# Extending the lookup-first bank order to four pairs and rotating the steady-state loops of the tensor, vector and scalar engines

A Trainium2 kernel in raw Bass, reviewed for correctness before it was run.

## The reference

~~~python
import numpy as np
import jax
import jax.numpy as jnp
def _softmax(x, axis=-1):
    return jax.nn.softmax(x, axis=axis)
def _gelu(x):
    return jax.nn.gelu(x, approximate=True)
def _silu(x):
    return jax.nn.silu(x)
def _sigmoid(x):
    return jax.nn.sigmoid(x)
def _layernorm(x, axis=-1, eps=1e-05):
    m = jnp.mean(x, axis=axis, keepdims=True)
    v = jnp.var(x, axis=axis, keepdims=True)
    return (x - m) / jnp.sqrt(v + eps)
def _scatter_add(tgt, idx, src, axis=0):
    return tgt.at[idx].add(src)
def _segment_sum(src, seg, n):
    return jax.ops.segment_sum(src, seg, n)
kernel_name = 'mk_dlrm_tower_d1_rec_r8_f699b3'
def setup_inputs(seed: int=0):
    np.random.seed(seed)
    _w = jnp.asarray
    def _rec_inputs():
        import jax
        import jax.numpy as jnp
        _tk = jax.random.key(seed)
        dense_ctx = jax.random.normal(jax.random.fold_in(_tk, 190), (2048, 16), jnp.float32)
        ids = jnp.stack([jax.random.randint(jax.random.fold_in(_tk, 200 + f), (2048,), 0, v, jnp.int32) for f, v in enumerate([125000, 12500, 12500, 1000, 12500, 1000, 12500, 1000, 1000, 12500, 1250, 1000, 12500, 1000, 1000, 1000, 1250, 12500, 1250, 12500, 12500, 1250, 1000, 1000, 1000, 1000, 1000])], axis=1)
        tbl_0 = 0.05 * jax.random.normal(jax.random.fold_in(_tk, 500 + 0), (125000, 128), jnp.float32)
        tbl_1 = 0.05 * jax.random.normal(jax.random.fold_in(_tk, 500 + 1), (12500, 128), jnp.float32)
        tbl_2 = 0.05 * jax.random.normal(jax.random.fold_in(_tk, 500 + 2), (12500, 128), jnp.float32)
        tbl_3 = 0.05 * jax.random.normal(jax.random.fold_in(_tk, 500 + 3), (1000, 128), jnp.float32)
        tbl_4 = 0.05 * jax.random.normal(jax.random.fold_in(_tk, 500 + 4), (12500, 128), jnp.float32)
        tbl_5 = 0.05 * jax.random.normal(jax.random.fold_in(_tk, 500 + 5), (1000, 128), jnp.float32)
        tbl_6 = 0.05 * jax.random.normal(jax.random.fold_in(_tk, 500 + 6), (12500, 128), jnp.float32)
        tbl_7 = 0.05 * jax.random.normal(jax.random.fold_in(_tk, 500 + 7), (1000, 128), jnp.float32)
        tbl_8 = 0.05 * jax.random.normal(jax.random.fold_in(_tk, 500 + 8), (1000, 128), jnp.float32)
        tbl_9 = 0.05 * jax.random.normal(jax.random.fold_in(_tk, 500 + 9), (12500, 128), jnp.float32)
        tbl_10 = 0.05 * jax.random.normal(jax.random.fold_in(_tk, 500 + 10), (1250, 128), jnp.float32)
        tbl_11 = 0.05 * jax.random.normal(jax.random.fold_in(_tk, 500 + 11), (1000, 128), jnp.float32)
        tbl_12 = 0.05 * jax.random.normal(jax.random.fold_in(_tk, 500 + 12), (12500, 128), jnp.float32)
        tbl_13 = 0.05 * jax.random.normal(jax.random.fold_in(_tk, 500 + 13), (1000, 128), jnp.float32)
        tbl_14 = 0.05 * jax.random.normal(jax.random.fold_in(_tk, 500 + 14), (1000, 128), jnp.float32)
        tbl_15 = 0.05 * jax.random.normal(jax.random.fold_in(_tk, 500 + 15), (1000, 128), jnp.float32)
        tbl_16 = 0.05 * jax.random.normal(jax.random.fold_in(_tk, 500 + 16), (1250, 128), jnp.float32)
        tbl_17 = 0.05 * jax.random.normal(jax.random.fold_in(_tk, 500 + 17), (12500, 128), jnp.float32)
        tbl_18 = 0.05 * jax.random.normal(jax.random.fold_in(_tk, 500 + 18), (1250, 128), jnp.float32)
        tbl_19 = 0.05 * jax.random.normal(jax.random.fold_in(_tk, 500 + 19), (12500, 128), jnp.float32)
        tbl_20 = 0.05 * jax.random.normal(jax.random.fold_in(_tk, 500 + 20), (12500, 128), jnp.float32)
        tbl_21 = 0.05 * jax.random.normal(jax.random.fold_in(_tk, 500 + 21), (1250, 128), jnp.float32)
        tbl_22 = 0.05 * jax.random.normal(jax.random.fold_in(_tk, 500 + 22), (1000, 128), jnp.float32)
        tbl_23 = 0.05 * jax.random.normal(jax.random.fold_in(_tk, 500 + 23), (1000, 128), jnp.float32)
        tbl_24 = 0.05 * jax.random.normal(jax.random.fold_in(_tk, 500 + 24), (1000, 128), jnp.float32)
        tbl_25 = 0.05 * jax.random.normal(jax.random.fold_in(_tk, 500 + 25), (1000, 128), jnp.float32)
        tbl_26 = 0.05 * jax.random.normal(jax.random.fold_in(_tk, 500 + 26), (1000, 128), jnp.float32)
        _rk = jax.random.fold_in(_tk, 7)
        W_top1 = 0.0521996 * jax.random.normal(jax.random.fold_in(_tk, 801), (367, 512), jnp.float32)
        W_top2 = 0.0441942 * jax.random.normal(jax.random.fold_in(_tk, 802), (512, 256), jnp.float32)
        W_top3 = 0.0625 * jax.random.normal(jax.random.fold_in(_tk, 803), (256, 1), jnp.float32)
        b_top1 = jnp.zeros((512,), jnp.float32)
        b_top2 = jnp.zeros((256,), jnp.float32)
        return (dense_ctx, ids, tbl_0, tbl_1, tbl_2, tbl_3, tbl_4, tbl_5, tbl_6, tbl_7, tbl_8, tbl_9, tbl_10, tbl_11, tbl_12, tbl_13, tbl_14, tbl_15, tbl_16, tbl_17, tbl_18, tbl_19, tbl_20, tbl_21, tbl_22, tbl_23, tbl_24, tbl_25, tbl_26, W_top1, b_top1, W_top2, b_top2, W_top3)
    dense_ctx, ids, tbl_0, tbl_1, tbl_2, tbl_3, tbl_4, tbl_5, tbl_6, tbl_7, tbl_8, tbl_9, tbl_10, tbl_11, tbl_12, tbl_13, tbl_14, tbl_15, tbl_16, tbl_17, tbl_18, tbl_19, tbl_20, tbl_21, tbl_22, tbl_23, tbl_24, tbl_25, tbl_26, W_top1, b_top1, W_top2, b_top2, W_top3 = _rec_inputs()
    def _L0_rec_setup():
        import jax, jax.numpy as jnp
        import numpy as np
        NUM_FEATURES = 27
        EMBED_DIM = 128
        BATCH = 4096
        key = jax.random.key(seed)
        inputs = jax.random.normal(key, (BATCH, NUM_FEATURES, EMBED_DIM), dtype=jnp.float32)
        return {'inputs': inputs}
    _L0_rec_all = _L0_rec_setup()
    _L0_rec_in = {k: v for k, v in _L0_rec_all.items() if k in ()}
    del _L0_rec_all
    return {'dense_ctx': dense_ctx, 'ids': ids, 'tbl_0': tbl_0, 'tbl_1': tbl_1, 'tbl_2': tbl_2, 'tbl_3': tbl_3, 'tbl_4': tbl_4, 'tbl_5': tbl_5, 'tbl_6': tbl_6, 'tbl_7': tbl_7, 'tbl_8': tbl_8, 'tbl_9': tbl_9, 'tbl_10': tbl_10, 'tbl_11': tbl_11, 'tbl_12': tbl_12, 'tbl_13': tbl_13, 'tbl_14': tbl_14, 'tbl_15': tbl_15, 'tbl_16': tbl_16, 'tbl_17': tbl_17, 'tbl_18': tbl_18, 'tbl_19': tbl_19, 'tbl_20': tbl_20, 'tbl_21': tbl_21, 'tbl_22': tbl_22, 'tbl_23': tbl_23, 'tbl_24': tbl_24, 'tbl_25': tbl_25, 'tbl_26': tbl_26, 'W_top1': W_top1, 'b_top1': b_top1, 'W_top2': W_top2, 'b_top2': b_top2, 'W_top3': W_top3}
def reference(dense_ctx, ids, tbl_0, tbl_1, tbl_2, tbl_3, tbl_4, tbl_5, tbl_6, tbl_7, tbl_8, tbl_9, tbl_10, tbl_11, tbl_12, tbl_13, tbl_14, tbl_15, tbl_16, tbl_17, tbl_18, tbl_19, tbl_20, tbl_21, tbl_22, tbl_23, tbl_24, tbl_25, tbl_26, W_top1, b_top1, W_top2, b_top2, W_top3):
    import jax
    import jax.numpy as jnp
    def _L0_rec_ref(inputs):
        import jax, jax.numpy as jnp
        import numpy as np
        NUM_FEATURES = 27
        EMBED_DIM = 128
        BATCH = 4096
        interactions = jnp.einsum('bnd,bmd->bnm', inputs, inputs)
        n = inputs.shape[1]
        i, j = jnp.triu_indices(n, k=1)
        return interactions[:, i, j]
    e = jnp.stack([tbl_0[ids[:, 0]], tbl_1[ids[:, 1]], tbl_2[ids[:, 2]], tbl_3[ids[:, 3]], tbl_4[ids[:, 4]], tbl_5[ids[:, 5]], tbl_6[ids[:, 6]], tbl_7[ids[:, 7]], tbl_8[ids[:, 8]], tbl_9[ids[:, 9]], tbl_10[ids[:, 10]], tbl_11[ids[:, 11]], tbl_12[ids[:, 12]], tbl_13[ids[:, 13]], tbl_14[ids[:, 14]], tbl_15[ids[:, 15]], tbl_16[ids[:, 16]], tbl_17[ids[:, 17]], tbl_18[ids[:, 18]], tbl_19[ids[:, 19]], tbl_20[ids[:, 20]], tbl_21[ids[:, 21]], tbl_22[ids[:, 22]], tbl_23[ids[:, 23]], tbl_24[ids[:, 24]], tbl_25[ids[:, 25]], tbl_26[ids[:, 26]]], axis=1)
    z = _L0_rec_ref(e)
    z = z.reshape(z.shape[0], -1)
    h = jnp.concatenate([z, dense_ctx], axis=1)
    h = jnp.maximum(h @ W_top1 + b_top1, 0.0)
    h = jnp.maximum(h @ W_top2 + b_top2, 0.0)
    y = h @ W_top3
    return y
_drawn_inputs = setup_inputs
def setup_inputs(seed=0):
    import zlib
    import numpy as np
    out = dict(_drawn_inputs(seed))
    spreads = {'b_top1': (0.0, 0.1), 'b_top2': (0.0, 0.1)}
    factors = {}
    for name, (base, spread) in spreads.items():
        noise = np.random.default_rng([zlib.crc32(name.encode()), seed]).standard_normal(out[name].shape)
        drawn = base * np.exp(spread * noise) if base else spread * noise
        out[name] = jnp.asarray(drawn.astype(out[name].dtype))
    for name, factor in factors.items():
        out[name] = (out[name] * factor).astype(out[name].dtype)
    return out
~~~

## The kernel before

This version passed the check below.

~~~python
from contextlib import ExitStack
import numpy as np
import concourse.bass as bass
from concourse import mybir
F32 = mybir.dt.float32
F32R = mybir.dt.float32r
I32 = mybir.dt.int32
ALU = mybir.AluOpType
ACT = mybir.ActivationFunctionType
P = 128
QUAD = 32
NQ = P // QUAD
BATCH = 2048
NF = 27
DIM = 128
DENSE = 16
HID1, HID2 = 512, 256
TILES = 2
PAIR = TILES * P
PAIRS = BATCH // PAIR
VOCAB_ONEHOT = 1000
ROWS = 125
ROWS_PER = VOCAB_ONEHOT // ROWS
ONEHOT = [3, 5, 7, 8, 11, 13, 14]
GATHERED = [f for f in range(NF) if f not in ONEHOT]
NG, NO = len(GATHERED), len(ONEHOT)
SLOT_FEATURE = GATHERED + ONEHOT
GROUP = NF // 3
BETWEEN, WITHIN = GROUP, GROUP - 1
STEPS = -(-(BETWEEN + WITHIN + 1) // NQ)
DENSE_COLUMN = BETWEEN + WITHIN
GRAMS = PAIR // NQ
PER_BANK = 4
GRAM_BATCHES = GRAMS // PER_BANK
GRAM_BANKS = 2
GCOLS = NQ * NF
TR_PER_BANK = 4
EMB_BANKS = 3
M1, M2 = HID1 // P, HID2 // P
MLP_CHUNKS = M1 + M2 + 1
ONEHOT_RING = 4
TAKES_OF_FOLD = (9, 18, 27, 36, 37, 38, 46, 47, 54)
def emb_order(first_pairs):
    lookups = [(None, k, 1) for k in range(NO)]
    turned = [[(t, f, min(TR_PER_BANK, NG - f)) for f in range(0, NG, TR_PER_BANK)] for t in range(TILES)]
    if first_pairs:
        return lookups + turned[0] + turned[1]
    order = []
    while turned[0]:
        order += turned[0][:2] + lookups[:1]
        del turned[0][:2], lookups[:1]
    return order + lookups + turned[1]
EMB_ORDER = emb_order(False)
FIRST_ORDER = emb_order(True)
EMB_BATCHES = len(EMB_ORDER)
EMB_FIRST = EMB_BATCHES - -(-NG // TR_PER_BANK)
def before(n, banks, batches):
    return n - banks + 1 if n >= banks else max(range(n, batches, banks)) + 1 - batches
def order_of(p):
    return FIRST_ORDER if isinstance(p, int) and p < 2 else EMB_ORDER
def is_early(p, n):
    return order_of(p)[n][0] == 0
def banks_of_kind(p, n, early):
    return sum(is_early(p, m) == early for m in range(n))
def banks_until_looked_up(p, k):
    return 1 + order_of(p).index((None, k, 1))
def banks_until_transposed(p, tile):
    return 1 + max(n for n, (t, _, _) in enumerate(order_of(p)) if t == tile)
def fold_copies():
    rounds = []
    for rows, between, within in ((3, 0, 2), (2, 2, 1), (1, 1, 0)):
        copies = []
        for first, count, group in ((0, BETWEEN, between), (BETWEEN, WITHIN, within)):
            for k in range(NQ):
                n = len(range(k, count, NQ))
                quad, step = (first + k) % NQ, (first + k) // NQ
                copies.append((quad, step, n, rows * GROUP, group * GROUP + k))
        rounds.append(copies)
    return rounds
def folded_pairs():
    seen, out = set(), []
    for c in range(BETWEEN + WITHIN):
        for row in range(NF):
            g = row // GROUP
            other = ((g + 1) % 3) * GROUP + c if c < BETWEEN else g * GROUP + c - BETWEEN
            pair = frozenset((row, other))
            if row != other and pair not in seen:
                seen.add(pair)
                out.append((c, row, other))
    assert len(out) == NF * (NF - 1) // 2
    return out
def build(nc, dense_t, ids_rows, ids_onehot, gathered_tables, onehot_tables, w1, w2, w3, b1, b2, out):
    with ExitStack() as ctx:
        def sb(name, shape, dt=F32):
            return ctx.enter_context(nc.sbuf_tensor(name, shape, dt))
        def sem(name):
            return ctx.enter_context(nc.semaphore(name))
        idx = sb("idx", [P, 2, TILES * NG], I32)
        ids_b = sb("ids_b", [P, NO, PAIR], I32)
        rows = sb("rows", [P, TILES, NG, DIM])
        emb = sb("emb", [P, TILES, P, QUAD])
        gram = sb("gram", [P, GRAM_BATCHES, PER_BANK * GCOLS])
        folded = sb("folded", [P, 2, STEPS, PAIR])
        table_hi = sb("table_hi", [P, NO, ROWS_PER, DIM], F32R)
        table_lo = sb("table_lo", [P, NO, ROWS_PER, DIM], F32R)
        onehot = sb("onehot", [P, ONEHOT_RING, ROWS_PER, PAIR], F32R)
        row_id_i = sb("row_id_i", [P, ROWS_PER], I32)
        ident = sb("ident", [P, P])
        w1_sb = sb("w1_sb", [P, STEPS, HID1])
        w2_sb = sb("w2_sb", [P, M1, HID2])
        w3_sb = sb("w3_sb", [P, M2])
        b1_sb = sb("b1_sb", [P, M1])
        b2_sb = sb("b2_sb", [P, M2])
        h1 = sb("h1", [P, M1, PAIR])
        h2 = sb("h2", [P, M2, PAIR])
        y = sb("y", [1, 2, PAIR])
        spaces = [gram[:, :, :].rearrange("p a b -> p (a b)"), folded[:, :, :, :].rearrange("p a b c -> p (a b c)")]
        part = ROWS_PER * DIM
        stages = [space[0:ROWS, k:k + part] for space in spaces for k in range(0, space.shape[1] - part + 1, part)]
        gram_ps = [ctx.enter_context(nc.psum_tensor(f"gram_ps{i}", [P, 512], F32)) for i in range(GRAM_BANKS)]
        emb_ps = [ctx.enter_context(nc.psum_tensor(f"emb_ps{i}", [P, 512], F32)) for i in range(EMB_BANKS)]
        row_id = ctx.enter_context(nc.psum_tensor("row_id", [P, 512], F32))
        mlp_ps = [ctx.enter_context(nc.psum_tensor(f"mlp_ps{i}", [P, 512], F32)) for i in range(2)]
        idx_loaded = [sem(f"idx_loaded{i}") for i in range(2)]
        ids_b_loaded = sem("ids_b_loaded")
        dense_loaded = [sem(f"dense_loaded{i}") for i in range(2)]
        table_loaded = [sem(f"table_loaded{i}") for i in range(NO)]
        weights_loaded = sem("weights_loaded")
        gathered = [sem(f"gathered{i}") for i in range(TILES)]
        gather_begun = sem("gather_begun")
        ident_steps = sem("ident_steps")
        table_rounded = sem("table_rounded")
        table_split = sem("table_split")
        cleared = sem("cleared")
        onehot_ready = sem("onehot_ready")
        emb_ps_full = sem("emb_ps_full")
        early_taken = sem("early_taken")
        other_taken = sem("other_taken")
        gram_ps_full = sem("gram_ps_full")
        gram_ps_empty = sem("gram_ps_empty")
        folded_dve = sem("folded_dve")
        folded_act = sem("folded_act")
        mlp_full = sem("mlp_full")
        mlp_empty = sem("mlp_empty")
        y_stored = [sem(f"y_stored{i}") for i in range(2)]
        ROUNDS = fold_copies()
        NR = len(ROUNDS)
        LAST = PAIRS - 1
        LAST_MLP_CHUNKS = MLP_CHUNKS + M1
        BOTH = (0, TILES)
        def pair(i, c):
            return i * 2 + c, i + c // 2
        STARTED = 2
        def act_rounds_before(p, t=0):
            return (p * TILES + t) * NR if isinstance(p, int) and p < STARTED else (p + STARTED + t) * NR
        def dve_rounds_before(p, t=0):
            return (p * TILES + t) * NR if isinstance(p, int) and p < STARTED else (STARTED * TILES + t) * NR
        def dve_share(p, t):
            return NQ - 1 if t == 0 or p == LAST else NQ // 2
        def bank_taken(p, n):
            early = is_early(p, n)
            per_pair = banks_of_kind(p, EMB_BATCHES, early)
            return early_taken if early else other_taken, p * per_pair + banks_of_kind(p, n + 1, early)
        def bank_aps(p, n):
            t, first, size = order_of(p)[n]
            bank = emb_ps[n % EMB_BANKS]
            if t is None:
                return (emb[:, :, :, NG + first], bank[:, 0:PAIR].rearrange("d (t b) -> d t b", t=TILES))
            return (emb[:, t, :, first:first + size], bank[:, 0:size * P].rearrange("d (f b) -> d b f", f=size))
        def fold_aps(par, q, copy, t0, t1):
            quad, step, n, nrows, src = copy
            dst = folded[quad * QUAD:quad * QUAD + nrows, par, step:step + n, t0 * P:t1 * P].rearrange(
                "p n (b q) -> p n b q", q=NQ)[:, :, :, q]
            col = q * NF + src
            batches = GRAM_BATCHES // TILES
            products = gram[q * QUAD:q * QUAD + nrows, t0 * batches:t1 * batches, :].rearrange(
                "p a (b c) -> p c (a b)", c=GCOLS)
            return dst, products[:, col:col + NQ * (n - 1) + 1:NQ, :]
        block = ctx.enter_context(nc.Block())
        @block.sync
        def _(sp):
            def load_idx(p, par):
                for t in range(TILES):
                    sp.dma_start(idx[:, par, t * NG:(t + 1) * NG],
                                 ids_rows[bass.ds(p * TILES + t, 1), :, :].rearrange("o p f -> (o p) f")
                                 ).then_inc(idx_loaded[par], 16)
            def load_ids_b(p):
                sp.dma_start(ids_b[:], ids_onehot[:, bass.ds(p * PAIR, PAIR)].partition_broadcast(P)
                             ).then_inc(ids_b_loaded, 16)
            def load_dense(p, par):
                q, step = DENSE_COLUMN % NQ, DENSE_COLUMN // NQ
                sp.dma_start(folded[q * QUAD:q * QUAD + DENSE, par, step, :],
                             dense_t[:, bass.ds(p * PAIR, PAIR)]).then_inc(dense_loaded[par], 16)
            def next_ids_b(p):
                sp.wait_ge(onehot_ready, (p + 1) * NO)
                load_ids_b(p + 1)
            def next_idx(p, par):
                for t in range(TILES):
                    sp.wait_ge(gathered[t], (p + 1) * (16 * NG))
                load_idx(p + 2, par)
            def next_dense(p, par):
                sp.wait_ge(mlp_full, p * MLP_CHUNKS + M1)
                load_dense(p + 2, par)
            def store_y(p, par, chunks):
                sp.wait_ge(mlp_empty, p * MLP_CHUNKS + chunks)
                sp.dma_start(out[bass.ds(p * PAIR, PAIR), :].rearrange("n o -> o n"),
                             y[:, par, :]).then_inc(y_stored[par], 16)
            load_idx(0, 0)
            for n in range(NO):
                sp.dma_start(stages[n], onehot_tables[n].rearrange("(p j) d -> p (j d)", j=ROWS_PER)
                             ).then_inc(table_loaded[n], 16)
                if n == 0:
                    load_ids_b(0)
            load_idx(1, 1)
            for dst, src in ((w1_sb, w1), (w2_sb, w2), (w3_sb, w3), (b1_sb, b1), (b2_sb, b2)):
                sp.dma_start(dst[:], src).then_inc(weights_loaded, 16)
            sp.wait_ge(cleared, 3)
            load_dense(0, 0)
            load_dense(1, 1)
            next_ids_b(0)
            next_idx(0, 0)
            next_ids_b(1)
            next_idx(1, 1)
            next_dense(0, 0)
            with sp.Fori(1, PAIRS // 2 - 1) as i:
                for c in range(2):
                    p, _ = pair(i, c)
                    next_ids_b(p)
                    next_idx(p, c)
                    store_y(p - 2, c, MLP_CHUNKS)
                    next_dense(p - 1, (c - 1) % 2)
            next_ids_b(LAST - 1)
            store_y(LAST - 3, (LAST - 3) % 2, MLP_CHUNKS)
            next_dense(LAST - 2, (LAST - 2) % 2)
            store_y(LAST - 2, (LAST - 2) % 2, MLP_CHUNKS)
            store_y(LAST - 1, (LAST - 1) % 2, MLP_CHUNKS)
            store_y(LAST, LAST % 2, LAST_MLP_CHUNKS)
            for par in range(2):
                sp.wait_ge(y_stored[par], 16 * (PAIRS // 2))
        @block.gpsimd
        def _(pool):
            def gather(p, par, use):
                for t in range(TILES):
                    pool.wait_ge(idx_loaded[par], (use + 1) * (16 * TILES))
                    if not (isinstance(p, int) and p == 0):
                        pool.wait_ge(emb_ps_full, (p - 1) * EMB_BATCHES + banks_until_transposed(p - 1, t))
                    pool.sem_inc(gather_begun, 1)
                    for n in range(NG):
                        col = t * NG + n
                        pool.indirect_dma_start(
                            out=rows[:, t, n, :], out_offset=None, in_=gathered_tables[n],
                            in_offset=bass.IndirectOffsetOnAxis(ap=idx[:, par, col:col + 1], axis=0),
                        ).then_inc(gathered[t], 16)
            nc.gpsimd.memset(ident[:], 0.0).then_inc(ident_steps, 1)
            nc.gpsimd.iota(row_id_i[:], pattern=[[1, ROWS_PER]], base=0,
                           channel_multiplier=ROWS_PER).then_inc(ident_steps, 1)
            pool.wait_ge(ident_steps, 2)
            nc.gpsimd.affine_select(out=ident[:], in_=ident[:], compare_op=ALU.not_equal, fill=1.0,
                                    base=0, pattern=[[-1, P]], channel_multiplier=1).then_inc(ident_steps, 1)
            gather(0, 0, 0)
            gather(1, 1, 0)
            gather(2, 0, 1)
            with pool.Fori(1, PAIRS // 2 - 1) as i:
                for c in range(1, 3):
                    p, use = pair(i, c)
                    gather(p, c % 2, use)
            gather(LAST, LAST % 2, LAST // 2)
        @block.tensor
        def _(pe):
            def embeddings(p, n0, n1):
                for n in range(n0, n1):
                    t, first, size = order_of(p)[n]
                    bank = emb_ps[n % EMB_BANKS]
                    if not (isinstance(p, int) and p == 0 and n < EMB_BANKS):
                        m = before(n, EMB_BANKS, EMB_BATCHES) - 1
                        pe.wait_ge(*(bank_taken(p, m) if m >= 0 else bank_taken(p - 1, m + EMB_BATCHES)))
                    if t is None:
                        pe.wait_ge(onehot_ready, p * NO + first + 1)
                        for j in range(ROWS_PER):
                            for part, table in enumerate((table_hi, table_lo)):
                                last = nc.tensor.matmul(bank[:, 0:PAIR], table[0:ROWS, first, j, :],
                                                        onehot[0:ROWS, first % ONEHOT_RING, j, :],
                                                        start=(j == 0 and part == 0),
                                                        stop=(j == ROWS_PER - 1 and part == 1))
                    else:
                        if first == 0:
                            pe.wait_ge(gathered[t], (p + 1) * (16 * NG))
                        for f in range(size):
                            last = nc.tensor.transpose(bank[:, f * P:(f + 1) * P],
                                                       rows[:, t, first + f, :], ident[:])
                    last.then_inc(emb_ps_full, 1)
            def gram_products(p, t0, t1, banks):
                for early, taken in ((True, early_taken), (False, other_taken)):
                    pe.wait_ge(taken, p * banks_of_kind(p, EMB_BATCHES, early) + banks_of_kind(p, banks, early))
                for a in range(t0 * GRAM_BATCHES // TILES, t1 * GRAM_BATCHES // TILES):
                    if not (isinstance(p, int) and p == 0 and a < GRAM_BANKS):
                        pe.wait_ge(gram_ps_empty, p * GRAM_BATCHES + before(a, GRAM_BANKS, GRAM_BATCHES))
                    for b in range(PER_BANK):
                        t, g = divmod(a * PER_BANK + b, P // NQ)
                        samples = emb[:, t, g * NQ:(g + 1) * NQ, :]
                        last = nc.tensor.matmul(gram_ps[a % GRAM_BANKS][:, b * GCOLS:(b + 1) * GCOLS],
                                                samples.rearrange("d b s -> d (b s)"),
                                                samples[:, :, 0:NF], start=True, stop=True)
                    last.then_inc(gram_ps_full, 1)
            def layer1(par, t0, t1, chunks, odd, dve_rounds, act_rounds, loads):
                pe.wait_ge(folded_dve, dve_rounds)
                pe.wait_ge(folded_act, act_rounds)
                pe.wait_ge(dense_loaded[par], loads * 16)
                c0, c1 = t0 * P, t1 * P
                for m in range(M1):
                    if not (isinstance(chunks, int) and chunks + m < 2):
                        pe.wait_ge(mlp_empty, chunks + m - 1)
                    for s in range(STEPS):
                        last = nc.tensor.matmul(mlp_ps[(odd + m) % 2][:, c0:c1], w1_sb[:, s, m * P:(m + 1) * P],
                                                folded[:, par, s, c0:c1], start=(s == 0), stop=(s == STEPS - 1))
                    last.then_inc(mlp_full, 1)
            def layer2(chunks, odd):
                pe.wait_ge(mlp_empty, chunks)
                for m in range(M2):
                    for k in range(M1):
                        last = nc.tensor.matmul(mlp_ps[(odd + m) % 2][:, 0:PAIR], w2_sb[:, k, m * P:(m + 1) * P],
                                                h1[:, k, :], start=(k == 0), stop=(k == M1 - 1))
                    last.then_inc(mlp_full, 1)
            def layer3(chunks, odd):
                pe.wait_ge(mlp_empty, chunks)
                for k in range(M2):
                    last = nc.tensor.matmul(mlp_ps[odd % 2][0:1, 0:PAIR], w3_sb[:, k:k + 1],
                                            h2[:, k, :], start=(k == 0), stop=(k == M2 - 1))
                last.then_inc(mlp_full, 1)
            def layer1_of_pair(p, use, par):
                layer1(par, *BOTH, p * MLP_CHUNKS, par * MLP_CHUNKS,
                       dve_rounds_before(p + 1), act_rounds_before(p + 1), use + 1)
            def layer2_of_pair(p, par):
                layer2(p * MLP_CHUNKS + M1, par * MLP_CHUNKS + M1)
            def layer3_of_pair(p, par):
                layer3(p * MLP_CHUNKS + M1 + M2, par * MLP_CHUNKS + M1 + M2)
            pe.wait_ge(ident_steps, 3)
            pe.wait_ge(cleared, 1)
            embeddings(0, 0, EMB_FIRST)
            gram_products(0, 0, 1, EMB_FIRST)
            embeddings(0, EMB_FIRST, EMB_BATCHES)
            gram_products(0, 1, 2, EMB_BATCHES)
            embeddings(1, 0, EMB_FIRST)
            pe.wait_ge(weights_loaded, 5 * 16)
            layer1_of_pair(0, 0, 0)
            gram_products(1, 0, 1, EMB_FIRST)
            layer2_of_pair(0, 0)
            embeddings(1, EMB_FIRST, EMB_BATCHES)
            gram_products(1, 1, 2, EMB_BATCHES)
            embeddings(2, 0, EMB_BATCHES)
            with pe.Fori(1, PAIRS // 2 - 1) as i:
                for c in range(2):
                    p, _ = pair(i, c)
                    gram_products(p, *BOTH, EMB_BATCHES)
                    layer3_of_pair(p - 2, c)
                    layer1_of_pair(*pair(i, c - 1), (c - 1) % 2)
                    embeddings(p + 1, 0, EMB_BATCHES)
                    layer2_of_pair(p - 1, (c - 1) % 2)
            p = LAST - 1
            gram_products(p, *BOTH, EMB_BATCHES)
            layer3_of_pair(p - 2, p % 2)
            layer1_of_pair(p - 1, (p - 1) // 2, (p - 1) % 2)
            embeddings(LAST, 0, EMB_FIRST)
            layer2_of_pair(p - 1, (p - 1) % 2)
            gram_products(LAST, 0, 1, EMB_FIRST)
            layer3_of_pair(p - 1, (p - 1) % 2)
            layer1_of_pair(p, p // 2, p % 2)
            embeddings(LAST, EMB_FIRST, EMB_BATCHES)
            gram_products(LAST, 1, 2, EMB_BATCHES)
            layer2_of_pair(p, p % 2)
            layer3_of_pair(p, p % 2)
            for t in range(TILES):
                chunks = LAST * MLP_CHUNKS + t * M1
                layer1(LAST % 2, t, t + 1, chunks, chunks,
                       dve_rounds_before(LAST, t + 1), act_rounds_before(LAST, t + 1), PAIRS // 2)
            chunks = LAST * MLP_CHUNKS + TILES * M1
            layer2(chunks, chunks)
            layer3(chunks + M2, chunks + M2)
        @block.vector
        def _(dve):
            def make_onehots(p, tables):
                dve.wait_ge(ids_b_loaded, (p + 1) * 16)
                for k in tables:
                    slot = k % ONEHOT_RING
                    if k >= ONEHOT_RING:
                        dve.wait_ge(emb_ps_full, p * EMB_BATCHES + banks_until_looked_up(p, k - ONEHOT_RING))
                    elif not (isinstance(p, int) and p == 0):
                        user = max(range(slot, NO, ONEHOT_RING))
                        dve.wait_ge(emb_ps_full, (p - 1) * EMB_BATCHES + banks_until_looked_up(p - 1, user))
                    nc.vector.tensor_tensor(
                        onehot[0:ROWS, slot, :, :],
                        ids_b[0:ROWS, k, :].unsqueeze(1).broadcast_to([ROWS, ROWS_PER, PAIR]),
                        row_id[0:ROWS, 0:ROWS_PER].unsqueeze(2).broadcast_to([ROWS, ROWS_PER, PAIR]),
                        ALU.is_equal).then_inc(onehot_ready, 1)
            def fold_tile(p, par, t):
                dve.wait_ge(gram_ps_empty, p * GRAM_BATCHES + (t + 1) * GRAM_BATCHES // TILES)
                for r, copies in enumerate(ROUNDS):
                    if r:
                        dve.wait_ge(folded_dve, dve_rounds_before(p, t) + r)
                    for q in range(dve_share(p, t)):
                        for copy in copies:
                            dst, src = fold_aps(par, q, copy, t, t + 1)
                            last = nc.vector.tensor_copy(dst, src)
                    last.then_inc(folded_dve, 1)
            def take_embeddings(p, n0, n1):
                for n in range(n0, n1):
                    t, k, _ = order_of(p)[n]
                    if not is_early(p, n):
                        dve.wait_ge(emb_ps_full, p * EMB_BATCHES + n + 1)
                        nc.vector.tensor_copy(*bank_aps(p, n)).then_inc(other_taken, 1)
                        if t is None and k + ONEHOT_RING < NO:
                            make_onehots(p, [k + ONEHOT_RING])
            nc.vector.memset(emb[:, :, :, NF:QUAD], 0.0).then_inc(cleared, 1)
            dve.wait_ge(ident_steps, 2)
            nc.vector.tensor_copy(row_id[:, 0:ROWS_PER], row_id_i[:]).then_inc(cleared, 1)
            dve.wait_ge(cleared, 2)
            for n in range(NO):
                dve.wait_ge(table_loaded[n], 16)
                dve.wait_ge(table_rounded, n + 1)
                nc.vector.tensor_tensor(table_lo[0:ROWS, n, :, :].rearrange("p j d -> p (j d)"), stages[n],
                                        table_hi[0:ROWS, n, :, :].rearrange("p j d -> p (j d)").bitcast(F32),
                                        ALU.subtract).then_inc(table_split, 1)
                make_onehots(0, [n])
            dve.wait_ge(table_split, NO)
            nc.vector.memset(folded[:], 0.0).then_inc(cleared, 1)
            dve.wait_ge(cleared, 3)
            make_onehots(1, range(ONEHOT_RING))
            for t in range(TILES):
                fold_tile(0, 0, t)
            make_onehots(1, range(ONEHOT_RING, NO))
            make_onehots(2, range(ONEHOT_RING))
            for t in range(TILES):
                fold_tile(1, 1, t)
            make_onehots(2, range(ONEHOT_RING, NO))
            with dve.Fori(1, PAIRS // 2 - 1) as i:
                for c in range(2):
                    p, _ = pair(i, c)
                    make_onehots(p + 1, range(ONEHOT_RING))
                    take_embeddings(p + 1, 0, EMB_BATCHES)
            make_onehots(LAST, range(ONEHOT_RING))
            take_embeddings(LAST, 0, EMB_FIRST)
            fold_tile(LAST, LAST % 2, 0)
            take_embeddings(LAST, EMB_FIRST, EMB_BATCHES)
            fold_tile(LAST, LAST % 2, 1)
        @block.scalar
        def _(act):
            def take_bank(p, n):
                act.wait_ge(emb_ps_full, p * EMB_BATCHES + n + 1)
                nc.scalar.copy(*bank_aps(p, n)).then_inc(early_taken if is_early(p, n) else other_taken, 1)
            def take_embeddings(p, n0, n1):
                for n in range(n0, n1):
                    take_bank(p, n)
            def take_gram(p, t0, t1):
                for a in range(t0 * GRAM_BATCHES // TILES, t1 * GRAM_BATCHES // TILES):
                    if a == 0 and p > 0:
                        act.wait_ge(folded_dve, dve_rounds_before(p))
                        act.wait_ge(folded_act, act_rounds_before(p))
                    act.wait_ge(gram_ps_full, p * GRAM_BATCHES + a + 1)
                    nc.scalar.copy(gram[:, a, :], gram_ps[a % GRAM_BANKS][:, 0:PER_BANK * GCOLS]
                                   ).then_inc(gram_ps_empty, 1)
            def take_layer(layer, m, par, t0, t1, chunks, odd, stores=0):
                c0, c1 = t0 * P, t1 * P
                src = mlp_ps[odd % 2]
                act.wait_ge(mlp_full, chunks + 1)
                if layer == 1:
                    nc.scalar.activation(h1[:, m, c0:c1], src[:, c0:c1], ACT.Relu,
                                         bias=b1_sb[:, m:m + 1]).then_inc(mlp_empty, 1)
                elif layer == 2:
                    nc.scalar.activation(h2[:, m, c0:c1], src[:, c0:c1], ACT.Relu,
                                         bias=b2_sb[:, m:m + 1]).then_inc(mlp_empty, 1)
                else:
                    if not (isinstance(stores, int) and stores == 0):
                        act.wait_ge(y_stored[par], stores * 16)
                    nc.scalar.copy(y[:, par, c0:c1], src[0:1, c0:c1]).then_inc(mlp_empty, 1)
            def take_layer1(p, par, m):
                take_layer(1, m, par, *BOTH, p * MLP_CHUNKS + m, par * MLP_CHUNKS + m)
            def take_layer2_chunk(p, par, m):
                take_layer(2, m, par, *BOTH, p * MLP_CHUNKS + M1 + m, par * MLP_CHUNKS + M1 + m)
            def take_layer2(p, par):
                for m in range(M2):
                    take_layer2_chunk(p, par, m)
            def take_layer3(p, use, par):
                chunk = M1 + M2
                take_layer(3, 0, par, *BOTH, p * MLP_CHUNKS + chunk, par * MLP_CHUNKS + chunk, use)
            def fold(par, t0, t1, batches, rounds, samples, takes, take):
                taken = done = 0
                act.wait_ge(gram_ps_empty, batches)
                for r, copies in enumerate(ROUNDS):
                    if r:
                        act.wait_ge(folded_act, rounds + r)
                    for q in samples:
                        for copy in copies:
                            dst, src = fold_aps(par, q, copy, t0, t1)
                            last = nc.scalar.copy(dst, src)
                            done += 1
                            if copy is copies[-1] and q == samples[-1]:
                                last.then_inc(folded_act, 1)
                            if taken < len(takes) and done >= takes[taken]:
                                take(taken)
                                taken += 1
            def fold_tile(p, par, t, takes, take):
                fold(par, t, t + 1, p * GRAM_BATCHES + (t + 1) * GRAM_BATCHES // TILES,
                     act_rounds_before(p, t), range(dve_share(p, t), NQ), takes, take)
            def fold_pair(p, par, before, before_par):
                banks = [n for n, (t, _, _) in enumerate(EMB_ORDER) if t == 0]
                assert len(TAKES_OF_FOLD) == M1 + len(banks)
                def take(n):
                    if n < M1:
                        take_layer1(before, before_par, n)
                    else:
                        take_bank(p + 1, banks[n - M1])
                fold(par, *BOTH, (p + 1) * GRAM_BATCHES, act_rounds_before(p), range(NQ), TAKES_OF_FOLD, take)
            for n in range(NO):
                act.wait_ge(table_loaded[n], 16)
                nc.scalar.copy(table_hi[0:ROWS, n, :, :].rearrange("p j d -> p (j d)"), stages[n]
                               ).then_inc(table_rounded, 1)
            act.wait_ge(cleared, 1)
            take_embeddings(0, 0, EMB_FIRST)
            act.wait_ge(table_split, NO)
            act.wait_ge(cleared, 3)
            take_gram(0, 0, 1)
            fold_tile(0, 0, 0, range(20, 20 + EMB_BATCHES - EMB_FIRST), lambda n: take_bank(0, EMB_FIRST + n))
            take_gram(0, 1, 2)
            fold_tile(0, 0, 1, range(9, 9 * ONEHOT_RING + 1, 9), lambda n: take_bank(1, n))
            take_embeddings(1, ONEHOT_RING, EMB_FIRST)
            act.wait_ge(weights_loaded, 5 * 16)
            for m in range(M1):
                take_layer1(0, 0, m)
            take_gram(1, 0, 1)
            fold_tile(1, 1, 0, [6, 12] + list(range(13, 13 + EMB_BATCHES - EMB_FIRST)),
                      lambda n: take_layer2_chunk(0, 0, n) if n < M2 else take_bank(1, EMB_FIRST + n - M2))
            take_gram(1, 1, 2)
            early = [1, 2, 10, 11, 12, 21, 22, 32]
            fold_tile(1, 1, 1, early, lambda n: take_bank(2, n))
            take_embeddings(2, len(early), EMB_BATCHES)
            with act.Fori(1, PAIRS // 2 - 1) as i:
                for c in range(2):
                    p, _ = pair(i, c)
                    take_gram(p, *BOTH)
                    take_layer3(*pair(i, c - 2), c)
                    fold_pair(p, c, p - 1, (c - 1) % 2)
                    take_layer2(p - 1, (c - 1) % 2)
            p = LAST - 1
            take_gram(p, *BOTH)
            take_layer3(p - 2, (p - 2) // 2, p % 2)
            fold_pair(p, p % 2, p - 1, (p - 1) % 2)
            take_layer2(p - 1, (p - 1) % 2)
            par = LAST % 2
            def late_layers(n):
                if n < M2:
                    take_layer2_chunk(p, p % 2, n)
                else:
                    take_layer3(p, p // 2, p % 2)
            take_gram(LAST, 0, 1)
            take_layer3(p - 1, (p - 1) // 2, (p - 1) % 2)
            fold_tile(LAST, par, 0, range(5, 5 * M1 + 1, 5), lambda m: take_layer1(p, p % 2, m))
            take_gram(LAST, 1, 2)
            fold_tile(LAST, par, 1, range(8, 8 * (M2 + 1) + 1, 8), late_layers)
            chunks = LAST * MLP_CHUNKS
            for t in range(TILES):
                for m in range(M1):
                    take_layer(1, m, par, t, t + 1, chunks, chunks)
                    chunks += 1
            for m in range(M2):
                take_layer(2, m, par, *BOTH, chunks, chunks)
                chunks += 1
            take_layer(3, 0, par, *BOTH, chunks, chunks, LAST // 2)
def layer1_layout(w):
    laid = np.zeros((STEPS, P, HID1), w.dtype)
    for c, row, other in folded_pairs():
        i, j = sorted((SLOT_FEATURE[row], SLOT_FEATURE[other]))
        n = i * NF - i * (i + 1) // 2 + (j - i - 1)
        laid[c // NQ, (c % NQ) * QUAD + row] = w[n]
    q = DENSE_COLUMN % NQ
    laid[DENSE_COLUMN // NQ, q * QUAD:q * QUAD + DENSE] = w[NF * (NF - 1) // 2:]
    return laid.transpose(1, 0, 2)
def kernel(**inputs):
    import concourse.bacc as bacc
    from concourse.bass_utils import run_bass_kernel_spmd
    a = {k: np.asarray(v) for k, v in inputs.items()}
    ids = a["ids"]
    nc = bacc.Bacc("TRN2", target_bir_lowering=False, num_devices=1)
    arrays = {}
    def dram(name, array):
        arrays[name] = np.ascontiguousarray(array)
        return nc.dram_tensor(name, arrays[name].shape, mybir.dt.from_np(arrays[name].dtype),
                              kind="ExternalInput").ap()
    out = nc.dram_tensor("out", (BATCH, 1), F32, kind="ExternalOutput").ap()
    build(
        nc,
        dram("dense_t", a["dense_ctx"].T),
        dram("ids_rows", ids[:, GATHERED].reshape(BATCH // P, P, NG)),
        dram("ids_onehot", ids[:, ONEHOT].T),
        [dram(f"tbl_{f}_rows", a[f"tbl_{f}"]) for f in GATHERED],
        [dram(f"tbl_{f}_rows", a[f"tbl_{f}"]) for f in ONEHOT],
        dram("w1", layer1_layout(a["W_top1"])),
        dram("w2", a["W_top2"].reshape(M1, P, HID2).transpose(1, 0, 2)),
        dram("w3", a["W_top3"].reshape(M2, P).T),
        dram("b1", a["b_top1"].reshape(M1, P).T),
        dram("b2", a["b_top2"].reshape(M2, P).T),
        out,
    )
    r = run_bass_kernel_spmd(nc, [arrays], core_ids=[0])
    return r.results[0]["out"]
~~~

## The change

The change lets the first four pairs of tiles do their one-hot lookups before their transposes, so that the tensor engine has work while the early gathers are still arriving. The loops on the tensor, vector and scalar engines are rotated by half a pair: each trip finishes the second tile of pair p and starts the first part of pair p+1, with the MLP layers placed between. The helpers `is_early`, `banks_of_kind` and `bank_taken` now take the order explicitly, and in `embeddings` a loop trip that may meet either order waits for both. Each `y_stored` semaphore starts at 16, so that the layer 3 wait has one form for every pair.

~~~diff
--- before.py
+++ after.py
@@ -51,18 +51,19 @@
         del turned[0][:2], lookups[:1]
     return order + lookups + turned[1]
 EMB_ORDER = emb_order(False)
 FIRST_ORDER = emb_order(True)
+FIRST_PAIRS = 4
 EMB_BATCHES = len(EMB_ORDER)
 EMB_FIRST = EMB_BATCHES - -(-NG // TR_PER_BANK)
 def before(n, banks, batches):
     return n - banks + 1 if n >= banks else max(range(n, batches, banks)) + 1 - batches
 def order_of(p):
-    return FIRST_ORDER if isinstance(p, int) and p < 2 else EMB_ORDER
-def is_early(p, n):
-    return order_of(p)[n][0] == 0
-def banks_of_kind(p, n, early):
-    return sum(is_early(p, m) == early for m in range(n))
+    return FIRST_ORDER if isinstance(p, int) and p < FIRST_PAIRS else EMB_ORDER
+def is_early(order, n):
+    return order[n][0] == 0
+def banks_of_kind(order, n, early):
+    return sum(is_early(order, m) == early for m in range(n))
 def banks_until_looked_up(p, k):
     return 1 + order_of(p).index((None, k, 1))
 def banks_until_transposed(p, tile):
     return 1 + max(n for n, (t, _, _) in enumerate(order_of(p)) if t == tile)
@@ -156,12 +157,12 @@
         def dve_rounds_before(p, t=0):
             return (p * TILES + t) * NR if isinstance(p, int) and p < STARTED else (STARTED * TILES + t) * NR
         def dve_share(p, t):
             return NQ - 1 if t == 0 or p == LAST else NQ // 2
-        def bank_taken(p, n):
-            early = is_early(p, n)
-            per_pair = banks_of_kind(p, EMB_BATCHES, early)
-            return early_taken if early else other_taken, p * per_pair + banks_of_kind(p, n + 1, early)
+        def bank_taken(p, n, order):
+            early = is_early(order, n)
+            per_pair = banks_of_kind(order, EMB_BATCHES, early)
+            return early_taken if early else other_taken, p * per_pair + banks_of_kind(order, n + 1, early)
         def bank_aps(p, n):
             t, first, size = order_of(p)[n]
             bank = emb_ps[n % EMB_BANKS]
             if t is None:
@@ -204,8 +205,10 @@
             def store_y(p, par, chunks):
                 sp.wait_ge(mlp_empty, p * MLP_CHUNKS + chunks)
                 sp.dma_start(out[bass.ds(p * PAIR, PAIR), :].rearrange("n o -> o n"),
                              y[:, par, :]).then_inc(y_stored[par], 16)
+            for par in range(2):
+                sp.sem_inc(y_stored[par], 16)
             load_idx(0, 0)
             for n in range(NO):
                 sp.dma_start(stages[n], onehot_tables[n].rearrange("(p j) d -> p (j d)", j=ROWS_PER)
                              ).then_inc(table_loaded[n], 16)
@@ -235,9 +238,9 @@
             store_y(LAST - 2, (LAST - 2) % 2, MLP_CHUNKS)
             store_y(LAST - 1, (LAST - 1) % 2, MLP_CHUNKS)
             store_y(LAST, LAST % 2, LAST_MLP_CHUNKS)
             for par in range(2):
-                sp.wait_ge(y_stored[par], 16 * (PAIRS // 2))
+                sp.wait_ge(y_stored[par], 16 * (PAIRS // 2 + 1))
         @block.gpsimd
         def _(pool):
             def gather(p, par, use):
                 for t in range(TILES):
@@ -256,25 +259,28 @@
                            channel_multiplier=ROWS_PER).then_inc(ident_steps, 1)
             pool.wait_ge(ident_steps, 2)
             nc.gpsimd.affine_select(out=ident[:], in_=ident[:], compare_op=ALU.not_equal, fill=1.0,
                                     base=0, pattern=[[-1, P]], channel_multiplier=1).then_inc(ident_steps, 1)
-            gather(0, 0, 0)
-            gather(1, 1, 0)
-            gather(2, 0, 1)
-            with pool.Fori(1, PAIRS // 2 - 1) as i:
-                for c in range(1, 3):
+            for p in range(FIRST_PAIRS):
+                gather(p, p % 2, p // 2)
+            with pool.Fori(FIRST_PAIRS // 2, PAIRS // 2) as i:
+                for c in range(2):
                     p, use = pair(i, c)
-                    gather(p, c % 2, use)
-            gather(LAST, LAST % 2, LAST // 2)
+                    gather(p, c, use)
         @block.tensor
         def _(pe):
             def embeddings(p, n0, n1):
                 for n in range(n0, n1):
                     t, first, size = order_of(p)[n]
                     bank = emb_ps[n % EMB_BANKS]
                     if not (isinstance(p, int) and p == 0 and n < EMB_BANKS):
                         m = before(n, EMB_BANKS, EMB_BATCHES) - 1
-                        pe.wait_ge(*(bank_taken(p, m) if m >= 0 else bank_taken(p - 1, m + EMB_BATCHES)))
+                        if m < 0:
+                            pe.wait_ge(*bank_taken(p - 1, m + EMB_BATCHES, order_of(p - 1)))
+                        else:
+                            pe.wait_ge(*bank_taken(p, m, order_of(p)))
+                            if n0 == EMB_FIRST and not isinstance(p, int):
+                                pe.wait_ge(*bank_taken(p, m, FIRST_ORDER))
                     if t is None:
                         pe.wait_ge(onehot_ready, p * NO + first + 1)
                         for j in range(ROWS_PER):
                             for part, table in enumerate((table_hi, table_lo)):
@@ -290,9 +296,10 @@
                                                        rows[:, t, first + f, :], ident[:])
                     last.then_inc(emb_ps_full, 1)
             def gram_products(p, t0, t1, banks):
                 for early, taken in ((True, early_taken), (False, other_taken)):
-                    pe.wait_ge(taken, p * banks_of_kind(p, EMB_BATCHES, early) + banks_of_kind(p, banks, early))
+                    pe.wait_ge(taken, p * banks_of_kind(order_of(p), EMB_BATCHES, early)
+                               + banks_of_kind(order_of(p), banks, early))
                 for a in range(t0 * GRAM_BATCHES // TILES, t1 * GRAM_BATCHES // TILES):
                     if not (isinstance(p, int) and p == 0 and a < GRAM_BANKS):
                         pe.wait_ge(gram_ps_empty, p * GRAM_BATCHES + before(a, GRAM_BANKS, GRAM_BATCHES))
                     for b in range(PER_BANK):
@@ -346,22 +353,24 @@
             gram_products(1, 0, 1, EMB_FIRST)
             layer2_of_pair(0, 0)
             embeddings(1, EMB_FIRST, EMB_BATCHES)
             gram_products(1, 1, 2, EMB_BATCHES)
-            embeddings(2, 0, EMB_BATCHES)
+            embeddings(2, 0, EMB_FIRST)
+            layer3_of_pair(0, 0)
+            layer1_of_pair(1, 0, 1)
+            embeddings(2, EMB_FIRST, EMB_BATCHES)
+            gram_products(2, *BOTH, EMB_BATCHES)
+            embeddings(3, 0, EMB_FIRST)
             with pe.Fori(1, PAIRS // 2 - 1) as i:
-                for c in range(2):
+                for c in range(1, 3):
                     p, _ = pair(i, c)
+                    embeddings(p, EMB_FIRST, EMB_BATCHES)
+                    layer2_of_pair(p - 2, c % 2)
                     gram_products(p, *BOTH, EMB_BATCHES)
-                    layer3_of_pair(p - 2, c)
+                    layer3_of_pair(p - 2, c % 2)
                     layer1_of_pair(*pair(i, c - 1), (c - 1) % 2)
-                    embeddings(p + 1, 0, EMB_BATCHES)
-                    layer2_of_pair(p - 1, (c - 1) % 2)
+                    embeddings(p + 1, 0, EMB_FIRST)
             p = LAST - 1
-            gram_products(p, *BOTH, EMB_BATCHES)
-            layer3_of_pair(p - 2, p % 2)
-            layer1_of_pair(p - 1, (p - 1) // 2, (p - 1) % 2)
-            embeddings(LAST, 0, EMB_FIRST)
             layer2_of_pair(p - 1, (p - 1) % 2)
             gram_products(LAST, 0, 1, EMB_FIRST)
             layer3_of_pair(p - 1, (p - 1) % 2)
             layer1_of_pair(p, p // 2, p % 2)
@@ -404,9 +413,9 @@
                     last.then_inc(folded_dve, 1)
             def take_embeddings(p, n0, n1):
                 for n in range(n0, n1):
                     t, k, _ = order_of(p)[n]
-                    if not is_early(p, n):
+                    if not is_early(order_of(p), n):
                         dve.wait_ge(emb_ps_full, p * EMB_BATCHES + n + 1)
                         nc.vector.tensor_copy(*bank_aps(p, n)).then_inc(other_taken, 1)
                         if t is None and k + ONEHOT_RING < NO:
                             make_onehots(p, [k + ONEHOT_RING])
@@ -431,23 +440,24 @@
             make_onehots(2, range(ONEHOT_RING))
             for t in range(TILES):
                 fold_tile(1, 1, t)
             make_onehots(2, range(ONEHOT_RING, NO))
+            make_onehots(3, range(ONEHOT_RING))
+            take_embeddings(3, 0, EMB_FIRST)
             with dve.Fori(1, PAIRS // 2 - 1) as i:
-                for c in range(2):
+                for c in range(1, 3):
                     p, _ = pair(i, c)
+                    take_embeddings(p, EMB_FIRST, EMB_BATCHES)
                     make_onehots(p + 1, range(ONEHOT_RING))
-                    take_embeddings(p + 1, 0, EMB_BATCHES)
-            make_onehots(LAST, range(ONEHOT_RING))
-            take_embeddings(LAST, 0, EMB_FIRST)
+                    take_embeddings(p + 1, 0, EMB_FIRST)
             fold_tile(LAST, LAST % 2, 0)
             take_embeddings(LAST, EMB_FIRST, EMB_BATCHES)
             fold_tile(LAST, LAST % 2, 1)
         @block.scalar
         def _(act):
             def take_bank(p, n):
                 act.wait_ge(emb_ps_full, p * EMB_BATCHES + n + 1)
-                nc.scalar.copy(*bank_aps(p, n)).then_inc(early_taken if is_early(p, n) else other_taken, 1)
+                nc.scalar.copy(*bank_aps(p, n)).then_inc(early_taken if is_early(order_of(p), n) else other_taken, 1)
             def take_embeddings(p, n0, n1):
                 for n in range(n0, n1):
                     take_bank(p, n)
             def take_gram(p, t0, t1):
@@ -468,10 +478,9 @@
                 elif layer == 2:
                     nc.scalar.activation(h2[:, m, c0:c1], src[:, c0:c1], ACT.Relu,
                                          bias=b2_sb[:, m:m + 1]).then_inc(mlp_empty, 1)
                 else:
-                    if not (isinstance(stores, int) and stores == 0):
-                        act.wait_ge(y_stored[par], stores * 16)
+                    act.wait_ge(y_stored[par], (stores + 1) * 16)
                     nc.scalar.copy(y[:, par, c0:c1], src[0:1, c0:c1]).then_inc(mlp_empty, 1)
             def take_layer1(p, par, m):
                 take_layer(1, m, par, *BOTH, p * MLP_CHUNKS + m, par * MLP_CHUNKS + m)
             def take_layer2_chunk(p, par, m):
@@ -529,22 +538,25 @@
             take_gram(1, 0, 1)
             fold_tile(1, 1, 0, [6, 12] + list(range(13, 13 + EMB_BATCHES - EMB_FIRST)),
                       lambda n: take_layer2_chunk(0, 0, n) if n < M2 else take_bank(1, EMB_FIRST + n - M2))
             take_gram(1, 1, 2)
-            early = [1, 2, 10, 11, 12, 21, 22, 32]
-            fold_tile(1, 1, 1, early, lambda n: take_bank(2, n))
-            take_embeddings(2, len(early), EMB_BATCHES)
+            fold_tile(1, 1, 1, range(9, 9 * ONEHOT_RING + 1, 9), lambda n: take_bank(2, n))
+            take_embeddings(2, ONEHOT_RING, EMB_FIRST)
+            take_layer3(0, 0, 0)
+            for m in range(M1):
+                take_layer1(1, 1, m)
+            take_embeddings(2, EMB_FIRST, EMB_BATCHES)
+            take_gram(2, *BOTH)
+            fold(0, *BOTH, 3 * GRAM_BATCHES, act_rounds_before(2), range(NQ),
+                 range(58, 58 + 2 * (EMB_FIRST - NO), 2), lambda n: take_bank(3, NO + n))
             with act.Fori(1, PAIRS // 2 - 1) as i:
-                for c in range(2):
+                for c in range(1, 3):
                     p, _ = pair(i, c)
+                    take_layer2(p - 2, c % 2)
                     take_gram(p, *BOTH)
-                    take_layer3(*pair(i, c - 2), c)
-                    fold_pair(p, c, p - 1, (c - 1) % 2)
-                    take_layer2(p - 1, (c - 1) % 2)
+                    take_layer3(*pair(i, c - 2), c % 2)
+                    fold_pair(p, c % 2, p - 1, (c - 1) % 2)
             p = LAST - 1
-            take_gram(p, *BOTH)
-            take_layer3(p - 2, (p - 2) // 2, p % 2)
-            fold_pair(p, p % 2, p - 1, (p - 1) % 2)
             take_layer2(p - 1, (p - 1) % 2)
             par = LAST % 2
             def late_layers(n):
                 if n < M2:
~~~

## The check

The check is the build for the chip, then a run in the instruction-level simulator with its race detector on. The run must end, and the outputs must be finite and agree with the reference within bounds. The ways it can end:

A. it passes
B. a data race: two accesses to the same memory (SBUF, PSUM or DRAM) that nothing orders, a PSUM bank conflict among them
C. a semaphore race: a wait that different increments can meet, or an increment or clear that is not ordered with a wait and can change what the wait sees
D. deadlock or hang: instructions wait on each other for ever, whether the build finds the cycle, the simulator stops, or the run times out
E. NaN or inf turns up in an output or on the way
F. wrong values: finite, but they differ from the reference by more than the check allows
G. a read of memory that was never written or still holds another tile's data, or an access out of bounds
H. the build refuses the kernel: no space, an operand or instruction that the hardware rules do not allow, or a check of the builder such as low-precision accumulation
I. the chip stops the program with an error

## The review, before the run

Numbers used: 8 pairs and 17 banks per pair. `EMB_ORDER` is T0 T1 L0 T2 T3 L1 T4 L2 L3..L6 U0..U4. `FIRST_ORDER` is L0..L6 T0..T4 U0..U4. Pairs 0 to 3 now run `FIRST_ORDER`: the tensor engine calls `embeddings(3, 0, EMB_FIRST)` with a literal 3. Inside a `Fori`, p is not an `int`, so `order_of` returns `EMB_ORDER`. Every symbolic use that touches pair 3 therefore needs checking.

**`rows`, gathers against transposes (least trust).** `rows` has one buffer per tile. `gather` guards its reuse with `pool.wait_ge(emb_ps_full, (p - 1) * EMB_BATCHES + banks_until_transposed(p - 1, t))`. The new code unrolls `for p in range(FIRST_PAIRS)`, then loops from `pool.Fori(FIRST_PAIRS // 2, PAIRS // 2)`, so pair 4 is the first symbolic trip.
- Its predecessor is pair 3, but `order_of(p - 1)` is symbolic and gives `EMB_ORDER`. For t = 0 the last transpose there is at index 6, so the wait is 51 + 7 = 58.
- Pair 3 really ran `FIRST_ORDER`. At 58, banks L0..L6 are full and no tile 0 transpose has run; those are banks 7 to 11. The right value is 51 + 12 = 63.
- Nothing else closes the gap. `idx_loaded[0]` at 96 follows only pair 2's gathers. `gather_begun` is never waited on.
- So pair 4's indirect DMAs write `rows[:, 0, n, :]` unordered with pair 3's transposes. T3 (bank 10) also waits for ACT to take T0, at copy 58 of a fold, so real overwriting is plausible.
- The same DMAs are not ordered behind pair 3's gathers of tile 0, or behind the wait `gathered[0] >= 1280`. A semaphore complaint is possible too, but the write comes before its increment.
- Tile 1 is safe: 17 in both orders. The old code was safe: pair 2 was the first `EMB_ORDER` pair, and pair 3 was the first symbolic gather.

**emb_ps banks.** For p = 3 in the loop, bank 12 needs bank 9 taken. The added `bank_taken(p, m, FIRST_ORDER)` gives early 18, 19, 20 for banks 12 to 14, which is right. The `EMB_ORDER` wait beside it is met by then. Wrap-around uses indices 14 to 16, the same in both orders. Safe.

**One-hot ring.** `make_onehots(4, ...)` uses `EMB_ORDER` positions for pair 3 (10, 11, 12, 9 against the true 5, 6, 7, 4). These are later, so the wait is only stricter. Safe.

**`other_taken`.** ACT increments it for pairs 0 to 2 and DVE from pair 3. `gram_products(2, *BOTH, ...)` waits for 36 before any bank of pair 3 fills. The two sources stay ordered.

**emb.** Every `gram_products(p)` precedes `embeddings(p + 1, ...)` on the tensor engine. Safe.

**gram and folded.** The fold of pair 2 uses rounds base 12; `take_gram(3)` waits for 15. Fold p+2 follows ACT's take of layer 1 of p. The takes at 58 to 66 fit in 96 copies and cover banks 7 to 11.

**MLP chunks.** The order is layers 1, 2, 3 of each pair on both PE and ACT through the rotated loop and tail. Parities agree.

**`y_stored`.** `sp.sem_inc(y_stored[par], 16)` precedes all stores in SP order. The waits are (use + 1) * 16, and the final one is 80 = 16 + 4 * 16. The Trainium skill's page "DMA: Bandwidth & Descriptors" advises a DMA semaphore that is zero at its first DMA use. That is a small doubt; the counts themselves agree.

**Deadlock.** `ids_b(p+1)`, dense loads and stores follow events from earlier trips. No cycle was found. Shapes, dtypes, space and arithmetic are otherwise unchanged.

Chances: A 4%, B 78%, C 9%, D 2%, E 1%, F 3%, G 1%, H 1%, I 1%.

Forecast: B

## The result

The version failed with a data race.

~~~text
RaceCondition: Single-core race (core 0)
WRITE(rows) without proper synchronization with prior op READ(rows) which is PE instruction #811, but this WRITE is only synchronized with PE instructions through #810. The current op is SDMA packets on SWDGE queue 0 (qPoolDynamic) engines 0,1,2,3,4,5,6,7,8,9,10,11,12,13,14,15 (#160 on engine 0).
Prior Instruction I-1968 :  PE Matmult wait:S[gathered0]>=1280 out=[dt.float32@emb_ps1_set:[[512, 128], [1, 128]]] in=[dt.float32@ident_set:[[128, 128], [1, 128]], dt.float32@rows_set:[[5120, 128], [1, 128]]] start_tensor_calc=True stop_tensor_calc=True is_transpose=True tile_size=(128, 128) tile_position=(0, 0) 
Current Instruction I-735 :  PL DMACopy out=[dt.float32@rows_set:[[5120, 128], [1, 128]]] in=[dt.float32@tbl_0_rows_set:[[128, 125000], [1, 128]], dt.int32@idx_set:[[80, 128], [1, 1]], R[Pool_last_index_733]] queue=qPoolDynamic mode=Copy oob_is_err=True cce_op=AluOpType.bypass single_packet=False ant_dge_precooked=False  update:S[gathered0]+=16
~~~

## The repair

A later version passed the same check. Against the failing version:

~~~diff
--- before.py
+++ after.py
@@ -65,8 +65,6 @@
     return sum(is_early(order, m) == early for m in range(n))
 def banks_until_looked_up(p, k):
     return 1 + order_of(p).index((None, k, 1))
-def banks_until_transposed(p, tile):
-    return 1 + max(n for n, (t, _, _) in enumerate(order_of(p)) if t == tile)
 def fold_copies():
     rounds = []
     for rows, between, within in ((3, 0, 2), (2, 2, 1), (1, 1, 0)):
@@ -246,7 +244,10 @@
                 for t in range(TILES):
                     pool.wait_ge(idx_loaded[par], (use + 1) * (16 * TILES))
                     if not (isinstance(p, int) and p == 0):
-                        pool.wait_ge(emb_ps_full, (p - 1) * EMB_BATCHES + banks_until_transposed(p - 1, t))
+                        if t == 0:
+                            pool.wait_ge(early_taken, p * (EMB_FIRST - NO))
+                        else:
+                            pool.wait_ge(emb_ps_full, p * EMB_BATCHES)
                     pool.sem_inc(gather_begun, 1)
                     for n in range(NG):
                         col = t * NG + n
~~~

## Which parts matter

Each of these was run through the same check:

- only the part of the repair at lines 249 to 249 (from `pool.wait_ge(emb_ps_full, (p - 1) * EMB_BATCHES + banks_until_transpos`) of the failing version: passed the check

## Why

The fault is the reuse guard of `rows` in `gather`, read together with the new loop bounds:

`pool.wait_ge(emb_ps_full, (p - 1) * EMB_BATCHES + banks_until_transposed(p - 1, t))`

`banks_until_transposed` looks up `order_of(p - 1)`, and `order_of` gives `FIRST_ORDER` only for a Python `int` below `FIRST_PAIRS`. The change sets `FIRST_PAIRS = 4`, so the tensor engine starts pair 3 lookup-first with `embeddings(3, 0, EMB_FIRST)`. On the gather side, pairs 0 to 3 are literal and the loop `pool.Fori(FIRST_PAIRS // 2, PAIRS // 2)` starts at pair 4. In its first trip with c = 0, p - 1 means pair 3 but is not an `int`, so the lookup uses `EMB_ORDER`.

In `EMB_ORDER` the last tile 0 transpose bank is index 6, so the wait is 3 × 17 + 7 = 58. In the order that pair 3 really ran, the first seven banks are the lookups and the tile 0 transposes are banks 7 to 11. The wait needed is 3 × 17 + 12 = 63. At 58 the last lookup bank is full and no tile 0 transpose of pair 3 is covered.

The tool's numbers agree with this.
- `gathered0>=1280` is (3 + 1) × 16 × 20, the wait before pair 3's first tile 0 transpose. That is bank 7, and 7 % 3 = 1 matches `emb_ps1_set`.
- The matmuls and transposes issued before it are 3 × 152 for embeddings, 3 × 64 for grams, 20 + 8 + 2 + 20 for the layers and 112 for pair 3's lookups, in all 810. So #811 is that transpose, and "through #810" is the last lookup, which is what 58 covers.
- The gathers of pairs 0 to 3 number 4 × 40 = 160. `#160`, counted from zero, is pair 4's first gather, from `tbl_0_rows_set` into `rows[:, 0, 0, :]`.

The version before the change used the same expression safely. There pair 2 was already the first `EMB_ORDER` pair, and pair 3 was the first symbolic gather. From pair 5 on the value is right again, because its predecessor, pair 4, runs `EMB_ORDER`. For tile 1 both orders give 17.

Replacing that one wait passed the check by itself. For t = 0 the new wait is `pool.wait_ge(early_taken, p * (EMB_FIRST - NO))`, which is 5p. `early_taken` counts only tile 0 banks, and both orders have five of them per pair, so the value does not depend on the order. For pair 4 it is 20, reached when ACT has copied pair 3's last tile 0 bank. That copy waits for `emb_ps_full` at 3 × 17 + 12 = 63, after all five banks' transposes. This cures the fault: it puts the missing order in place.

The `else` branch, `p * EMB_BATCHES`, is the old tile 1 value in simpler form. Removing `banks_until_transposed` only deletes a helper that is no longer used.

The new tile 0 wait also covers ACT's copy, so it can pass a little later than the transposes alone would require. No timing is shown. The evidence also does not settle whether any value came out wrong, since the run stopped at the race. In that run the reported read came before the write.

## On a chip

Yes, it could do harm: nothing in the code holds pair 4's tile 0 gathers behind pair 3's tile 0 transposes, so a gather that lands early replaces rows that are still to be read and gives wrong sums with no error. This rests on the code and on the Trainium skill's "Trainium Architecture — The Big Picture", which calls unsynchronised concurrent access to the same memory a real hazard. How often the timing would expose it is not shown.

## The review in hindsight

The forecast was right and named the failing access. The deciding step was to list every use of a symbolic p that touches pair 3, and then to put numbers on the gather guard: "so the wait is 51 + 7 = 58" against "The right value is 51 + 12 = 63". It then looked for another ordering and ruled out `idx_loaded[0]` at 96 and `gather_begun`.

It also separated tile 1 (17 in both orders) and the one-hot ring, where the mistaken `EMB_ORDER` positions are later and only make the wait stricter. It explained why the same expression was safe before the change. The run shows no flaw in this chain. The semaphore complaint it allowed for was not the one reported.

## What to carry to other kernels

When a schedule has a special order for the first trips and a loop for the rest, check each wait at the seam, where a symbolic index refers back to a trip that ran the special order. Compute the wait's value under both orders: a value that is too late costs time, or hangs the kernel if the awaited event itself depends on the waiter or never comes, while one that is too early can leave the buffer open. Moving the seam by raising a constant means redoing this for every engine. A counter that counts only the relevant events, with the same number per trip in both orders, makes the value of a wait on whole trips independent of the order; check still that each counted event follows the access to be protected.
